# A change to a kernel

A Trainium2 kernel in Tile. Each change is traced through the code before it is run; then its result is given, and at the end why.

## The inputs

The reference program's inputs, by name, type and shape:

~~~text
L0_attn_x: float32 [16, 256, 128]
L0_attn_W_in: float32 [128, 256]
L0_attn_conv_x_w: float32 [4, 1, 128]
L0_attn_conv_x_b: float32 [128]
L0_attn_conv_z_w: float32 [4, 1, 128]
L0_attn_conv_z_b: float32 [128]
L0_attn_W_xdbl: float32 [128, 96]
L0_attn_W_dt: float32 [64, 128]
L0_attn_inv_dt: float32 [128]
L0_attn_D: float32 [128]
L0_attn_W_out: float32 [256, 128]
L0_attn_b_out: float32 [128]
L0_ffn_Wqkv: float32 [6, 128, 3072]
L0_ffn_q_scale: float32 [6, 64]
L0_ffn_k_scale: float32 [6, 64]
L0_ffn_Wo: float32 [6, 1024, 128]
L0_ffn_ln_g: float32 [6, 128]
L0_ffn_ln_b: float32 [6, 128]
L0_ffn_W1: float32 [6, 128, 682]
L0_ffn_b1: float32 [6, 682]
L0_ffn_W2: float32 [6, 341, 128]
L0_ffn_b2: float32 [6, 128]
~~~

## The kernel

This version passes the check below.

~~~python
from contextlib import ExitStack
import concourse.bass as bass
import concourse.tile as tile
from concourse import mybir
from concourse._compat import with_exitstack
from concourse.masks import make_identity
FP = mybir.dt.float32
BF = mybir.dt.bfloat16
I32 = mybir.dt.int32
AF = mybir.ActivationFunctionType
ALU = mybir.AluOpType
AX = mybir.AxisListType
B, L, DM = 16, 256, 128
NT = B * L
DEPTH = 6
H, DH, W = 16, 64, 32
NP = H // 2
DI = 341
CH = [(0, 128), (128, 128), (256, DI - 256)]
NS, DTR = 16, 64
G = 512
NG = NT // G
NB = L // 128
VW = DH + 1
@with_exitstack
def tile_kernel(ctx: ExitStack, tc: tile.TileContext, a, out):
    nc = tc.nc
    PSUM = bass.MemoryType.PSUM
    const = ctx.enter_context(tc.tile_pool(name="const", bufs=1))
    wts = ctx.enter_context(tc.tile_pool(name="wts", bufs=1))
    p = ctx.enter_context(tc.tile_pool(name="at", bufs=1))
    ff = ctx.enter_context(tc.tile_pool(name="ff", bufs=1))
    mb = ctx.enter_context(tc.tile_pool(name="mb", bufs=1))
    far = ctx.enter_context(tc.tile_pool(name="far", bufs=2, space=bass.MemoryType.DRAM))
    pst = ctx.enter_context(tc.tile_pool(name="pst", bufs=1, space=PSUM))
    psz = ctx.enter_context(tc.tile_pool(name="psz", bufs=2, space=PSUM))
    where = dict(q="b", k="b", v="c", qT="c", kT="a", s="c", w="b", av="a", o="a", h="cab")
    def pair(name, which):
        return pst.tile([128, 1024], FP, name=name, tag=which)
    def bank(name):
        return psz.tile([128, G], FP, name=name, tag="z")
    xT = const.tile([128, B, L + 1], FP, name="xT")
    nc.gpsimd.memset(xT[64:128, :, 0:1], 0.0)
    halves = ((slice(0, 64), 0), (slice(64, 128), 1))
    x_rows = a["x"].rearrange("(n p) d -> p n d", p=128)
    out_rows = out.rearrange("(n p) d -> p n d", p=128)
    ident = const.tile([128, 128], FP, name="ident")
    make_identity(nc, ident)
    mhalf = const.tile([128, 4], FP, name="mhalf")
    nc.gpsimd.memset(mhalf, -0.5)
    wqkv_of, wo_of, ffw_of, qks_of, tab_of = {}, {}, {}, {}, {}
    def load_wqkv(layer, i):
        w = wts.tile([128, H * DH], FP, name="wqkv", bufs=4)
        nc.sync.dma_start(out=w, in_=a["Wqkv"][layer, :, i * 1024 : (i + 1) * 1024])
        wqkv_of[layer, i] = w
    def load_qks(layer):
        qks = wts.tile([128, 4 * DH], FP, name="qks")
        nc.sync.dma_start(out=qks, in_=a["qks"][layer].partition_broadcast(128))
        qks_of[layer] = qks
    def load_first(g):
        xt = ff.tile([128, 4, DM], FP, name="first", bufs=2)
        nc.sync.dma_start(out=xt, in_=x_rows[:, 4 * g : 4 * g + 4, :])
        return xt
    first_rows = [load_first(0)]
    load_wqkv(0, 0)
    load_qks(0)
    load_wqkv(0, 1)
    first_rows.append(load_first(1))
    rot = const.tile([128, NB, 4, DH], FP, name="rot")
    nc.scalar.dma_start(out=rot, in_=a["rot"])
    mask_f = ff.tile([128, 3, 64], FP, name="mask_f", tag="gl", bufs=2)
    nc.scalar.dma_start(out=mask_f, in_=a["mask"])
    mp = const.tile([128, 5], FP, name="mp")
    w_in = ff.tile([128, 2 * DM], FP, name="w_in", tag="gl", bufs=2)
    taps = p.tile([128, 4, 2 * DM], FP, name="taps", tag="o")
    w_xd = const.tile([128, DTR + 2 * NS], FP, name="w_xd")
    w_dt = const.tile([DTR, DM], FP, name="w_dt")
    w_out = const.tile([128, 2, DM], FP, name="w_out")
    lnp = const.tile([128, 2, DEPTH], FP, name="lnp")
    b1 = const.tile([128, DEPTH, 6], FP, name="b1")
    b2 = const.tile([128, DEPTH], FP, name="b2")
    for to, what in (
        (taps, a["taps"].partition_broadcast(128)),
        (w_in, a["W_in"]),
        (mp, a["mp"]),
        (w_xd, a["W_xdbl"]),
        (w_dt, a["W_dt"]),
        (w_out, a["W_out"].rearrange("(c p) m -> p c m", p=128)),
        (lnp, a["ln"]),
        (b1, a["b1"]),
        (b2, a["b2"]),
    ):
        nc.sync.dma_start(out=to, in_=what)
    mask = const.tile([128, 3, 64], BF, name="mask")
    ident_h = const.tile([128, 128], BF, name="ident_h")
    w_conv = const.tile([128, 4, 2 * DM], FP, name="w_conv")
    twice = const.tile([128, 1], FP, name="twice")
    def make_constants():
        nc.vector.tensor_tensor(twice, mp[:, 2:3], mp[:, 2:3], ALU.add)
        nc.vector.tensor_copy(ident_h, ident)
        nc.vector.tensor_copy(mask, mask_f)
        nc.vector.tensor_tensor(
            w_conv, taps, w_in.unsqueeze(1).to_broadcast([128, 4, 2 * DM]), ALU.mult
        )
    def load_wo(layer):
        wo = wts.tile([128, NP, DM], FP, name="wo")
        nc.sync.dma_start(out=wo, in_=a["Wo"][layer].rearrange("(c p) m -> p c m", p=128))
        wo_of[layer] = wo
    def load_ffn_weights(layer):
        w1 = wts.tile([128, 2 * DI], FP, name="w1")
        nc.sync.dma_start(out=w1, in_=a["W1"][layer])
        w2 = wts.tile([128, 3, DM], FP, name="w2")
        for c, (c0, n) in enumerate(CH):
            nc.sync.dma_start(out=w2[0:n, c, :], in_=a["W2"][layer, c0 : c0 + n, :])
        ffw_of[layer] = w1, w2
    def make_tab(layer):
        tab = wts.tile([128, NB, 4 * DH], FP, name="tab", bufs=2)
        nc.vector.tensor_tensor(
            tab,
            rot.rearrange("p n f d -> p n (f d)"),
            qks_of[layer].unsqueeze(1).to_broadcast([128, NB, 4 * DH]),
            ALU.mult,
        )
        tab_of[layer] = tab
    def bn_rows(pool, mv, xt, which):
        for i in which:
            st = pool.tile([128, 6], FP, name="st", bufs=2)
            nc.vector.bn_stats(st, xt[:, i, :])
            nc.vector.bn_aggr(mv[:, i, :], st)
    def row_rstd(pool, mv):
        rstd = pool.tile([128, 4], FP, name="rstd", bufs=2)
        nc.gpsimd.tensor_scalar(rstd, mv[:, :, 1], 1e-5, None, ALU.add)
        nc.gpsimd.tensor_tensor(rstd, rstd, mhalf, ALU.pow)
        return rstd
    def row_stats(pool, xt):
        mv = pool.tile([128, 4, 2], FP, name="mv", bufs=2)
        bn_rows(pool, mv, xt, range(4))
        return mv, row_rstd(pool, mv)
    def normed(to, xt, mv, rstd):
        for i in range(4):
            nc.vector.tensor_scalar(
                to[:, i, :], xt[:, i, :], mv[:, i, 0:1], rstd[:, i : i + 1],
                ALU.subtract, ALU.mult,
            )
    def turned(xt, name):
        pt = bank(name)
        for i in range(4):
            nc.tensor.transpose(pt[:, i * 128 : (i + 1) * 128], xt[:, i, :], ident)
        return pt
    xn_of = {}
    def first_norm(g):
        if len(first_rows) <= g:
            first_rows.append(load_first(g))
        xt = first_rows[g]
        yield
        stats = row_stats(ff, xt)
        yield
        normed(xt, xt, *stats)
        yield
        pt = turned(xt, "pt1")
        xn_of[g] = far.tile([128, G], FP, name="xn", bufs=NG)
        for hh, o in halves:
            at = xT[hh, 2 * g : 2 * g + 2, o : o + L]
            nc.scalar.copy(at, pt[hh].rearrange("p (s t) -> p s t", s=2))
            nc.sync.dma_start(out=xn_of[g][hh].rearrange("p (s t) -> p s t", s=2), in_=at)
        yield
    pads = [const.tile([128, 2, L + 3], FP, name=f"pad{i}") for i in range(2)]
    for t in pads:
        nc.gpsimd.memset(t[:, :, 0:1], 0.0)
        nc.gpsimd.memset(t[:, :, L + 1 : L + 3], 0.0)
    s_of = {}
    def before_scan(g, to):
        pad = pads[g % 2]
        nc.sync.dma_start(
            out=pad[:, :, 1 : L + 1], in_=xn_of[g].rearrange("p (s t) -> p s t", s=2)
        )
        yield
        cvs = []
        for half in range(2):
            pz = bank("pz")
            for k in range(4):
                nc.tensor.matmul(
                    pz.rearrange("p (s t) -> p s t", s=2),
                    w_conv[:, k, half * 128 : (half + 1) * 128],
                    pad[:, :, k : k + L],
                    start=(k == 0),
                    stop=(k == 3),
                )
            cv = mb.tile([128, G], FP, name=f"cv{half}")
            nc.scalar.activation(cv, pz, AF.Identity, bias=mp[:, half : half + 1])
            cvs.append(cv)
            yield
        for cv in cvs:
            nc.scalar.activation(cv, cv, AF.Silu)
        u, z = cvs
        to["z"] = far.tile([128, G], FP, name="z")
        nc.sync.dma_start(out=to["z"], in_=z)
        yield
        pl = bank("pl")
        nc.tensor.matmul(pl[0 : DTR + 2 * NS], w_xd, u, start=True, stop=True)
        low = mb.tile([DTR + 2 * NS, G], FP, name="low", tag="w")
        nc.scalar.copy(low, pl[0 : DTR + 2 * NS])
        rows = to["rows"] = far.tile([2, NS, G], FP, name="rows")
        nc.sync.dma_start(
            out=rows.rearrange("r n t -> (r n) t"), in_=low[DTR : DTR + 2 * NS]
        )
        yield
        pd = bank("pd")
        nc.tensor.matmul(pd, w_dt, low[0:DTR], start=True, stop=True)
        delta = mb.tile([128, G], FP, name="v", bufs=2)
        nc.scalar.activation(delta, pd, AF.Softplus, bias=twice)
        yield
        du = mb.tile([128, G], FP, name="du", bufs=2)
        nc.vector.tensor_tensor(du, delta, u, ALU.mult)
        nc.gpsimd.memset(delta[:, L : L + 1], 1e30)
        y = mb.tile([128, G], FP, name="y", bufs=2)
        nc.vector.tensor_scalar_mul(y, u, mp[:, 3:4])
        to.update(delta=delta, du=du, y=y)
        yield
    of, bc, dA, hs = {}, {}, {}, {}
    now = [None, None]
    def bring():
        g, n = now
        if n + 2 < NS:
            bc[n + 2] = mb.tile([128, 2, G], FP, name="bc", bufs=3)
            nc.sync.dma_start(
                out=bc[n + 2], in_=of[g]["rows"][:, n + 2, :].partition_broadcast(128)
            )
        if n == NS - 1:
            of[g]["zt"] = mb.tile([128, G], FP, name="z", tag="w")
            nc.sync.dma_start(out=of[g]["zt"], in_=of[g]["z"])
    def weigh():
        g, n = now
        if 0 < n <= NS:
            y = of[g]["y"]
            nc.gpsimd.tensor_tensor(hs[n - 1], bc[n - 1][:, 1, :], hs[n - 1], ALU.mult)
            nc.gpsimd.tensor_tensor(y, y, hs[n - 1], ALU.add)
    def advance():
        g, n = now
        if 0 <= n < NS:
            hs[n] = mb.tile([128, G], FP, name="hs", bufs=2)
            nc.vector.tensor_tensor_scan(
                hs[n], dA[n], bc[n][:, 0, :], 0.0, ALU.mult, ALU.add
            )
    def decay():
        g, n = now
        if 0 <= n + 1 < NS:
            dA[n + 1] = mb.tile([128, G], FP, name="dA", bufs=2)
            nc.scalar.activation(dA[n + 1], of[g]["delta"], AF.Exp, scale=-float(n + 2))
    def drive():
        g, n = now
        if 0 <= n + 1 < NS:
            nc.gpsimd.tensor_tensor(
                bc[n + 1][:, 0, :], bc[n + 1][:, 0, :], of[g]["du"], ALU.mult
            )
    def put_out():
        g, n = now
        if n == NS + 1:
            y = of[g]["y"]
            po = bank("po")
            nc.tensor.matmul(po, w_out[:, 0, :], y, start=True, stop=False)
            nc.tensor.matmul(po, w_out[:, 1, :], of[g]["zt"], start=False, stop=True)
            nc.scalar.activation(y, po, AF.Identity, bias=mp[:, 4:5])
            s_of[g] = far.tile([128, G], FP, name="s", bufs=NG)
            nc.sync.dma_start(out=s_of[g], in_=y)
    def feed_forward(layer, g):
        if g == 0:
            load_ffn_weights(layer)
        w1, w2 = ffw_of[layer]
        yield
        yield
        pt = bank("pt1")
        for i in range(4):
            c0 = (i % NB) * 128
            nc.tensor.transpose(
                pt[:, i * 128 : (i + 1) * 128], xT[:, 2 * g + i // NB, c0 : c0 + 128], ident
            )
        pt = pt.rearrange("p (n d) -> p n d", n=4)
        stats = row_stats(ff, pt)
        yield
        xt = ff.tile([128, 4, DM], FP, name="xt")
        normed(xt, pt, *stats)
        yield
        yield
        pt = turned(xt, "pt1")
        xn = ff.tile([128, G], FP, name="xn")
        nc.scalar.activation(
            xn, pt, AF.Identity,
            bias=lnp[:, 1, layer : layer + 1], scale=lnp[:, 0, layer : layer + 1],
        )
        yield
        yield
        yield
        u = ff.tile([128, 3, G], FP, name="u")
        for c, (c0, n) in enumerate(CH):
            ph = pair("ph", where["h"][c])
            for i in range(2):
                nc.tensor.matmul(
                    ph[0:n, i * G : (i + 1) * G],
                    w1[:, i * DI + c0 : i * DI + c0 + n],
                    xn,
                    start=True,
                    stop=True,
                )
            gl = ff.tile([128, G], FP, name="gl", bufs=2)
            nc.scalar.activation(
                gl[0:n], ph[0:n, G : 2 * G], AF.Gelu, bias=b1[0:n, layer, 3 + c : 4 + c]
            )
            nc.vector.scalar_tensor_tensor(
                u[0:n, c, :],
                ph[0:n, 0:G],
                b1[0:n, layer, c : c + 1],
                gl[0:n],
                ALU.add,
                ALU.mult,
            )
        yield
        yield
        po = bank("po")
        for c, (c0, n) in enumerate(CH):
            nc.tensor.matmul(po, w2[0:n, c, :], u[0:n, c, :], start=(c == 0), stop=(c == 2))
        for hh, o in halves:
            res = xT[hh, 2 * g : 2 * g + 2, o : o + L]
            nc.vector.scalar_tensor_tensor(
                res,
                po[hh].rearrange("p (s t) -> p s t", s=2),
                b2[hh, layer : layer + 1],
                res,
                ALU.add,
                ALU.add,
            )
        if layer == DEPTH - 1:
            ending.append(g)
        yield
    def end(g):
        xr = ff.tile([128, 4, DM], FP, name="xr", tag="xt")
        nc.sync.dma_start(out=xr, in_=x_rows[:, 4 * g : 4 * g + 4, :])
        sT = ff.tile([128, G], FP, name="sT", tag="gl", bufs=2)
        nc.sync.dma_start(out=sT, in_=s_of[g])
        sg = ff.tile([128, 2, L], FP, name="xn")
        for hh, o in halves:
            nc.scalar.activation(sg[hh], xT[hh, 2 * g : 2 * g + 2, o : o + L], AF.Silu)
        sg = sg.rearrange("p s t -> p (s t)")
        nc.vector.tensor_tensor(sg, sg, sT, ALU.mult)
        pt = bank("pt1")
        for i in range(4):
            cc = slice(i * 128, (i + 1) * 128)
            nc.tensor.transpose(pt[:, cc], sg[:, cc], ident)
        nc.vector.tensor_tensor(xr, pt.rearrange("p (n d) -> p n d", n=4), xr, ALU.add)
        nc.sync.dma_start(out=out_rows[:, 4 * g : 4 * g + 4, :], in_=xr)
    BL = B * NB
    blocks = [dict(layer=n // BL, s=n % BL // NB, blk=n % NB) for n in range(DEPTH * BL)]
    vts = [const.tile([128, 2, NP, VW], FP, name=f"vt{i}") for i in range(NB)]
    v2s = [const.tile([128, 4, NP * VW], FP, name=f"v2{i}") for i in range(NB)]
    kTs = [const.tile([128, NP, W + L], FP, name=f"kT{i}") for i in range(2)]
    for t in vts:
        nc.gpsimd.memset(t[:, :, :, DH : DH + 1], 1.0)
    for o in (0, 64):
        nc.gpsimd.memset(v2s[0][o : o + W, 0, :], 0.0)
    for t in kTs:
        nc.gpsimd.memset(t[:, :, 0:W], 0.0)
    def product(n, i, pq):
        b = blocks[n]
        layer, s, blk = b["layer"], b["s"], b["blk"]
        wq = wqkv_of[layer, i]
        xb = xT[:, s, blk * 128 : (blk + 1) * 128]
        for c in range(2):
            cc = slice(c * 512, (c + 1) * 512)
            nc.tensor.matmul(pq[:, cc], xb, wq[:, cc], start=True, stop=True)
        if n % BL == BL - 1 and i < 2 and layer + 1 < DEPTH:
            load_wqkv(layer + 1, i + 1)
        return pq
    def project(n, i):
        blocks[n]["pq", i] = product(n, i, pair("pq", where["qk"[i] if n >= 3 else "qw"[i]]))
    def square(n, i):
        b = blocks[n]
        b["sq", i] = p.tile([128, 1024], FP, name="sq", bufs=2)
        nc.scalar.activation(b["sq", i], b["pq", i], AF.Square)
    def table(n, i, j):
        b = blocks[n]
        return tab_of[b["layer"]][:, b["blk"], (2 * i + j) * DH : (2 * i + j + 1) * DH]
    def rotate(n, i):
        b = blocks[n]
        t1 = b["qk", i] = p.tile([128, 1024], FP, name="t1", bufs=6)
        nc.vector.tensor_tensor(
            t1.rearrange("p (h d) -> p h d", h=H),
            b["pq", i].rearrange("p (h d) -> p h d", h=H),
            table(n, i, 0).unsqueeze(1).to_broadcast([128, H, DH]),
            ALU.mult,
        )
    def rotate2(n, i):
        b = blocks[n]
        t2 = b["t2", i] = p.tile([128, 1024], FP, name="t2", bufs=2)
        nc.vector.tensor_tensor(
            t2.rearrange("p (h f d) -> p h f d", h=H, f=2),
            b["pq", i].rearrange("p (h f d) -> p h f d", h=H, f=2)[:, :, ::-1, :],
            table(n, i, 1).rearrange("p (f d) -> p f d", f=2)
            .unsqueeze(1)
            .to_broadcast([128, H, 2, DH // 2]),
            ALU.mult,
        )
    def add(n, i):
        b = blocks[n]
        nc.gpsimd.dma_start(out=b["qk", i], in_=b["t2", i], accum_op=ALU.add)
    def values(n):
        blocks[n]["pv"] = product(n, 2, pair("pq", where["v"]))
    def hand_out(n):
        b = blocks[n]
        blk, pq = b["blk"], b["pv"]
        vt = vts[blk]
        nc.scalar.copy(
            vt[:, :, :, 0:DH].rearrange("p r c d -> p c r d"),
            pq.rearrange("p (c r d) -> p c r d", c=NP, r=2),
        )
        vt = vt.rearrange("p r c d -> p r (c d)")
        v2 = v2s[blk]
        for r in range(2):
            o = r * 64
            if blk:
                before = vts[blk - 1].rearrange("p r c d -> p r (c d)")
                nc.sync.dma_start(out=v2[o : o + W, 0, :], in_=before[96:128, r, :])
            nc.sync.dma_start(out=v2[o + W : o + 64, 0, :], in_=vt[0:W, r, :])
            for j in range(1, 4):
                nc.sync.dma_start(
                    out=v2[o : o + 64, j, :], in_=vt[W * (j - 1) : W * (j + 1), r, :]
                )
    def lengths(n, i):
        b = blocks[n]
        if i == 0:
            b["ss"] = blocks[n - 1]["ss"] if n % 2 else p.tile([128, 4 * H], FP, name="ss", bufs=2)
        j = 2 * (n % 2) + i
        nc.vector.tensor_reduce(
            b["ss"][:, j * H : (j + 1) * H],
            b["sq", i].rearrange("p (h d) -> p h d", h=H),
            AX.X,
            ALU.add,
        )
    def guess(n):
        ss = blocks[n]["ss"]
        nc.vector.tensor_scalar_max(ss, ss, 1e-24)
        y = p.tile([128, 4 * H], FP, name="y", bufs=2)
        yi = y.bitcast(I32)
        nc.vector.tensor_scalar(yi, ss.bitcast(I32), 1, None, ALU.logical_shift_right)
        nc.vector.tensor_scalar(yi, yi, -1.0, float(0x5F3759DF), ALU.mult, ALU.add)
        blocks[n - 1]["inv"] = blocks[n]["inv"] = y
    def refine(n):
        ss, y = blocks[n]["ss"], blocks[n]["inv"]
        t = p.tile([128, 4 * H], FP, name="t", bufs=2)
        for _ in range(3):
            nc.gpsimd.tensor_tensor(t, y, y, ALU.mult)
            nc.gpsimd.tensor_tensor(t, t, ss, ALU.mult)
            nc.gpsimd.tensor_scalar(t, t, -0.5, 1.5, ALU.mult, ALU.add)
            nc.gpsimd.tensor_tensor(y, y, t, ALU.mult)
    def scale(n, i):
        b = blocks[n]
        j = 2 * (n % 2) + i
        t3 = b["qk", i].rearrange("p (h d) -> p h d", h=H)
        nc.gpsimd.tensor_tensor(
            t3,
            t3,
            b["inv"][:, j * H : (j + 1) * H].unsqueeze(2).to_broadcast([128, H, DH]),
            ALU.mult,
        )
    def transposed(of, pt):
        for c in range(NP):
            cc = slice(c * 128, (c + 1) * 128)
            nc.tensor.transpose(pt[:, cc], of[:, cc], ident)
        return pt
    def evict(to, pt):
        nc.scalar.copy(to, pt.rearrange("p (c t) -> p c t", c=NP))
    def turn(n, i):
        b = blocks[n]
        b["pt", i] = transposed(b["qk", i], pair("pt", where[("qT", "kT")[i]]))
    def turned_q(n):
        b = blocks[n]
        b["qT"] = p.tile([128, NP, 128], FP, name="qT")
        evict(b["qT"], b["pt", 0])
    def turned_k(n):
        b = blocks[n]
        blk = b["blk"]
        b["kT"] = kTs[b["s"] % 2]
        evict(b["kT"][:, :, W + blk * 128 : W + (blk + 1) * 128], b["pt", 1])
    def score(n):
        b = blocks[n]
        blk, qT, kT = b["blk"], b["qT"], b["kT"]
        pscore = b["ps"] = pair("pscore", where["s"])
        sc4 = pscore.rearrange("p (r c k) -> p r c k", r=2, c=NP)
        for j in range(4):
            for r in range(2):
                jj, ii = slice(j * W, (j + 1) * W), slice((j + r) % 4 * W, ((j + r) % 4 + 1) * W)
                nc.tensor.matmul(
                    sc4[jj, r],
                    ident_h[ii, ii],
                    mask[ii, r if blk == 0 else 2, :].unsqueeze(1).to_broadcast([W, NP, 64]),
                    start=True,
                    stop=False,
                    skip_group_check=True,
                )
        for c in range(NP):
            for j in range(4):
                jj = slice(j * W, (j + 1) * W)
                k0 = blk * 128 + j * W
                for r in range(2):
                    rr = slice(r * 64, (r + 1) * 64)
                    nc.tensor.matmul(
                        sc4[jj, r, c, :],
                        qT[rr, c, jj],
                        kT[rr, c, k0 : k0 + 64],
                        start=False,
                        stop=True,
                        skip_group_check=True,
                    )
    def greatest(n):
        b = blocks[n]
        pscore = b["ps"]
        top = b["top"] = p.tile([128, 2, NP], FP, name="top", bufs=2)
        nc.vector.tensor_reduce(
            top.rearrange("p r c -> p (r c)"),
            pscore.rearrange("p (h k) -> p h k", h=H),
            AX.X,
            ALU.max,
        )
    def subtract(n):
        b = blocks[n]
        at = b["at"] = p.tile([128, 1024], FP, name="at")
        nc.vector.tensor_tensor(
            at.rearrange("p (c r k) -> p r c k", c=NP, r=2),
            b["ps"].rearrange("p (r c k) -> p r c k", r=2, c=NP),
            b["top"].unsqueeze(3).to_broadcast([128, 2, NP, 64]),
            ALU.subtract,
        )
    def soften(n):
        at = blocks[n]["at"]
        nc.scalar.activation(at, at, AF.Exp)
    def turn_weights(n):
        b = blocks[n]
        b["pt", 2] = transposed(b["at"], pair("pt", where["w"]))
    def turned_weights(n):
        b = blocks[n]
        b["aT"] = p.tile([128, NP, 128], FP, name="aT")
        evict(b["aT"], b["pt", 2])
    def attend(n):
        b = blocks[n]
        aT, v2 = b["aT"], v2s[b["blk"]]
        b["pav"] = pair("pav", where["av"]).rearrange("p (r x) -> p r x", r=2)[:, :, 0 : 7 * VW]
        b["pav"] = b["pav"].rearrange("p r (c d) -> p r c d", c=7)
        b["pav7"] = [bank("pav7") for r in range(2)]
        for c in (7, 0, 1, 2, 3, 4, 5, 6):
            for j in range(4):
                jj = slice(j * W, (j + 1) * W)
                for r in range(2):
                    rr = slice(r * 64, (r + 1) * 64)
                    nc.tensor.matmul(
                        b["pav7"][r][jj, 0:VW] if c == 7 else b["pav"][jj, r, c, :],
                        aT[rr, c, jj],
                        v2[rr, j, c * VW : (c + 1) * VW],
                        start=True,
                        stop=True,
                    )
    def divide_last(n):
        b = blocks[n]
        o = b["o"] = p.tile([128, 1024], FP, name="o")
        o4 = o.rearrange("p (c r d) -> p r c d", c=NP, r=2)
        den = b["den"] = p.tile([128, 2, NP], FP, name="den", bufs=2)
        for r in range(2):
            last = b["pav7"][r]
            nc.vector.reciprocal(den[:, r, 7:8], last[:, DH : DH + 1])
            nc.scalar.activation(o4[:, r, 7, :], last[:, 0:DH], AF.Copy, scale=den[:, r, 7:8])
    def divide(n):
        b = blocks[n]
        o4 = b["o"].rearrange("p (c r d) -> p r c d", c=NP, r=2)
        den = b["den"]
        nc.vector.reciprocal(den[:, :, 0:7].unsqueeze(3), b["pav"][:, :, :, DH : DH + 1])
        nc.vector.tensor_tensor(
            o4[:, :, 0:7, :],
            b["pav"][:, :, :, 0:DH],
            den[:, :, 0:7].unsqueeze(3).to_broadcast([128, 2, 7, DH]),
            ALU.mult,
        )
    def turn_out(n):
        b = blocks[n]
        if b["blk"] == 0:
            b["oT"] = p.tile([128, NP, L], FP, name="oT")
        else:
            b["oT"] = blocks[n - 1]["oT"]
        b["pt", 3] = transposed(b["o"], pair("pt", where["o"]))
    def turned_out(n):
        b = blocks[n]
        t0 = b["blk"] * 128
        evict(b["oT"][:, :, t0 : t0 + 128], b["pt", 3])
    def close(n):
        b = blocks[n]
        wo = wo_of[b["layer"]]
        pw = b["pw"] = bank("pw")
        for c in range(NP):
            nc.tensor.matmul(
                pw[:, 0:L],
                wo[:, c, :],
                b["oT"][:, c, :],
                start=(c == 0),
                stop=(c == NP - 1),
            )
    def residual(n):
        b = blocks[n]
        pw = b["pw"]
        for hh, o in halves:
            res = xT[hh, b["s"], o : o + L]
            nc.vector.tensor_tensor(res, pw[hh, 0:L], res, ALU.add)
        blocks[n - 1] = blocks[n] = None
        if n % BL == BL - 1 and b["layer"] + 1 < DEPTH:
            load_wo(b["layer"] + 1)
    feeds, ending = [], []
    def clock():
        for g in range(NG):
            while "y" not in of[g]:
                yield None, None
            if g + 1 < NG:
                preparing.append(before_scan(g + 1, of.setdefault(g + 1, {})))
            for n in range(-2, NS + 2):
                yield g, n
    preparing = [before_scan(0, of.setdefault(0, {}))]
    scan = clock()
    def prepare():
        next(preparing[-1], None)
    def state(part):
        if now[1] is not None:
            part()
    def norms_on():
        for one in norms[1:]:
            next(one, None)
    def feed():
        if feeds:
            try:
                next(feeds[0])
            except StopIteration:
                feeds.pop(0)
    order = (
        (turn_weights, 0),
        (lengths, 3, 1),
        (guess, 3),
        (feed, None),
        (feed, None),
        (turned_weights, 0),
        (score, 1),
        (project, 4, 0),
        (square, 4, 0),
        (greatest, 1),
        (subtract, 1),
        (refine, 3),
        (attend, 0),
        (divide_last, 0),
        (values, 1),
        (soften, 1),
        (scale, 2, 0),
        (rotate, 4, 0),
        (rotate2, 4, 0),
        (prepare, None),
        (hand_out, 1),
        (divide, 0),
        (scale, 2, 1),
        (lengths, 4, 0),
        (state, None, drive),
        (norms_on, None),
        (project, 4, 1),
        (turn_out, 0),
        (square, 4, 1),
        (rotate, 4, 1),
        (turned_out, 0),
        (add, 4, 0),
        (rotate2, 4, 1),
        (feed, None),
        (turn, 2, 0),
        (state, None, decay),
        (turned_q, 2),
        (state, None, bring),
        (turn, 2, 1),
        (state, None, weigh),
        (close, 0),
        (state, None, put_out),
        (state, None, advance),
        (residual, 0),
        (turned_k, 2),
        (add, 4, 1),
    )
    last = DEPTH * BL - 1
    with tc.manual_schedule():
        norms = [first_norm(0), first_norm(1)]
        for _ in norms[0]:
            pass
        make_constants()
        make_tab(0)
        load_wqkv(0, 2)
        load_wo(0)
        for n in range(-4, last + 1):
            for g in range(2, NG):
                if n == 3 * g - 9:
                    norms.append(first_norm(g))
            layer = n // BL + 1
            if 0 < layer < DEPTH:
                if n % BL == BL // 2:
                    load_wqkv(layer, 0)
                    load_qks(layer)
                elif n % BL == BL // 2 + 4:
                    make_tab(layer)
            now[:] = next(scan, (None, None))
            for step, ahead, *args in order:
                if step in (guess, refine, close, residual) and (n + ahead) % 2 == 0:
                    continue
                if ahead is None:
                    step(*args)
                elif 0 <= n + ahead <= last:
                    step(n + ahead, *args)
            if ending:
                end(ending.pop(0))
            if n >= 0 and n % 4 == 3:
                feeds.append(feed_forward(n // BL, n % BL // 4))
        while feeds:
            feed()
        for g in ending:
            end(g)
def _constants():
    import numpy as np
    f = np.float32
    row, key = np.arange(128)[:, None] % W, np.arange(64)[None, :]
    seen = (key >= row) & (key <= row + W)
    first = seen & ((np.arange(128)[:, None] >= W) | (key >= W))
    mask = np.stack([first, np.roll(first, W, 0), seen], 1)
    mask = np.where(mask, f(0), f(-1e30)).astype(f)
    half = np.arange(0, DH, 2, dtype=f)
    inv_freq = f(1) / f(10000) ** (half / f(DH))
    t = np.arange(L, dtype=f)
    freqs = t[:, None] * inv_freq[None, :]
    freqs = np.concatenate([freqs, freqs], -1)
    base = (half + f(0.4 * DH)) / f(1.4 * DH)
    power = (t - f(L // 2)) / f(W // 2)
    scale = base[None, :] ** power[:, None]
    scale = np.concatenate([scale, scale], -1)
    cos, sin = np.cos(freqs), np.sin(freqs)
    sin = np.concatenate([-sin[:, : DH // 2], sin[:, DH // 2 :]], -1)
    inv = f(1) / scale
    inv = f(8) * inv
    rot = np.stack([cos * scale, sin * scale, cos * inv, sin * inv], 1).astype(f)
    rot = rot.reshape(NB, 128, 4, DH).transpose(1, 0, 2, 3)
    return np.ascontiguousarray(mask), np.ascontiguousarray(rot)
def _laid_out(i):
    import numpy as np
    def n(name):
        return np.asarray(i[name])
    mask, rot = _constants()
    qs, ks = n("L0_ffn_q_scale"), n("L0_ffn_k_scale")
    def halves_swapped(s):
        return np.concatenate([s[:, DH // 2 :], s[:, : DH // 2]], -1)
    b1 = np.zeros((128, DEPTH, 6), np.float32)
    for part in range(2):
        for c, (c0, m) in enumerate(CH):
            at = part * DI + c0
            b1[:m, :, 3 * part + c] = n("L0_ffn_b1")[:, at : at + m].T
    taps = np.concatenate([n(f"L0_attn_conv_{k}_w")[:, 0, :] for k in "xz"], 1)
    mp = [n(f"L0_attn_{k}")[:, None] for k in ("conv_x_b", "conv_z_b", "inv_dt", "D", "b_out")]
    arrays = {
        "x": n("L0_attn_x").reshape(NT, DM),
        "W_in": n("L0_attn_W_in"),
        "W_xdbl": n("L0_attn_W_xdbl"),
        "W_dt": n("L0_attn_W_dt"),
        "W_out": n("L0_attn_W_out"),
        "taps": taps,
        "mp": np.concatenate(mp, 1),
        "Wqkv": n("L0_ffn_Wqkv"),
        "Wo": n("L0_ffn_Wo"),
        "W1": n("L0_ffn_W1"),
        "W2": n("L0_ffn_W2"),
        "qks": np.concatenate([qs, halves_swapped(qs), ks, halves_swapped(ks)], 1),
        "ln": np.stack([n("L0_ffn_ln_g").T, n("L0_ffn_ln_b").T], 1),
        "b1": b1,
        "b2": n("L0_ffn_b2").T,
        "mask": mask,
        "rot": rot,
    }
    return {k: np.ascontiguousarray(v) for k, v in arrays.items()}
def kernel(**inputs):
    import concourse.bacc as bacc
    from concourse.bass_utils import run_bass_kernel_spmd as run
    nc = bacc.Bacc("TRN2", target_bir_lowering=False, num_devices=1, dynamic_dma_scratch_size=512)
    arrays = _laid_out(inputs)
    aps = {
        k: nc.dram_tensor(f"in_{k}", v.shape, mybir.dt.from_np(v.dtype), kind="ExternalInput").ap()
        for k, v in arrays.items()
    }
    out = nc.dram_tensor("out", (NT, DM), FP, kind="ExternalOutput").ap()
    with tile.TileContext(nc) as tc:
        tile_kernel(tc, aps, out)
    r = run(nc, [{f"in_{k}": v for k, v in arrays.items()}], core_ids=[0])
    return r.results[0]["out"].reshape(B, L, DM)
~~~

## The check

Each version is built for the chip and then run in the instruction-level simulator with its race detector on. The run must end, and the outputs must be finite and agree with the reference within bounds. A version can fail by a data race, a semaphore race, a deadlock, NaN or inf, wrong values, a read of memory that it has not written, or a refusal by the build. The simulator fills memory that was never written with NaN and refuses most reads of bytes that still belong to an earlier tile. Tile gives a tile its slot at its first write; tiles of one tag take their slots in the order in which the code first writes them, while other ready work may be reordered; a deadlock over slots is found when the kernel is built.

## Change 1, to the kernel above

~~~diff
--- before.py
+++ after.py
@@ -21,7 +21,6 @@
 G = 512
 NG = NT // G
 NB = L // 128
-VW = DH + 1
 @with_exitstack
 def tile_kernel(ctx: ExitStack, tc: tile.TileContext, a, out):
     nc = tc.nc
@@ -34,12 +33,14 @@
     far = ctx.enter_context(tc.tile_pool(name="far", bufs=2, space=bass.MemoryType.DRAM))
     pst = ctx.enter_context(tc.tile_pool(name="pst", bufs=1, space=PSUM))
     psz = ctx.enter_context(tc.tile_pool(name="psz", bufs=2, space=PSUM))
-    where = dict(q="b", k="b", v="c", qT="c", kT="a", s="c", w="b", av="a", o="a", h="cab")
+    where = dict(m="a", z1="a", z2="c", q="b", k="b", v="c", qT="c", kT="a", s="c", w="b", av="a", o="a", h="cab")
     def pair(name, which):
         return pst.tile([128, 1024], FP, name=name, tag=which)
     def bank(name):
         return psz.tile([128, G], FP, name=name, tag="z")
-    xT = const.tile([128, B, L + 1], FP, name="xT")
+    xflat = const.tile([128, W + B * (L + 1)], FP, name="xT")
+    xT = xflat[:, W:].rearrange("p (b t) -> p b t", b=B)
+    nc.gpsimd.memset(xflat[:, 0:W], 0.0)
     nc.gpsimd.memset(xT[64:128, :, 0:1], 0.0)
     halves = ((slice(0, 64), 0), (slice(64, 128), 1))
     x_rows = a["x"].rearrange("(n p) d -> p n d", p=128)
@@ -48,11 +49,11 @@
     make_identity(nc, ident)
     mhalf = const.tile([128, 4], FP, name="mhalf")
     nc.gpsimd.memset(mhalf, -0.5)
-    wqkv_of, wo_of, ffw_of, qks_of, tab_of = {}, {}, {}, {}, {}
-    def load_wqkv(layer, i):
-        w = wts.tile([128, H * DH], FP, name="wqkv", bufs=4)
-        nc.sync.dma_start(out=w, in_=a["Wqkv"][layer, :, i * 1024 : (i + 1) * 1024])
-        wqkv_of[layer, i] = w
+    wqk_of, wvo_of, mix_of, ffw_of, qks_of, tab_of = {}, {}, {}, {}, {}, {}
+    def load_wqk(layer, i):
+        w = wts.tile([128, H * DH], FP, name="wqk", bufs=4)
+        nc.sync.dma_start(out=w, in_=a["Wqk"][layer, :, i * 1024 : (i + 1) * 1024])
+        wqk_of[layer, i] = w
     def load_qks(layer):
         qks = wts.tile([128, 4 * DH], FP, name="qks")
         nc.sync.dma_start(out=qks, in_=a["qks"][layer].partition_broadcast(128))
@@ -62,9 +63,9 @@
         nc.sync.dma_start(out=xt, in_=x_rows[:, 4 * g : 4 * g + 4, :])
         return xt
     first_rows = [load_first(0)]
-    load_wqkv(0, 0)
+    load_wqk(0, 0)
     load_qks(0)
-    load_wqkv(0, 1)
+    load_wqk(0, 1)
     first_rows.append(load_first(1))
     rot = const.tile([128, NB, 4, DH], FP, name="rot")
     nc.scalar.dma_start(out=rot, in_=a["rot"])
@@ -72,7 +73,7 @@
     nc.scalar.dma_start(out=mask_f, in_=a["mask"])
     mp = const.tile([128, 5], FP, name="mp")
     w_in = ff.tile([128, 2 * DM], FP, name="w_in", tag="gl", bufs=2)
-    taps = p.tile([128, 4, 2 * DM], FP, name="taps", tag="o")
+    taps = p.tile([128, 4, 2 * DM], FP, name="taps", tag="at", bufs=2)
     w_xd = const.tile([128, DTR + 2 * NS], FP, name="w_xd")
     w_dt = const.tile([DTR, DM], FP, name="w_dt")
     w_out = const.tile([128, 2, DM], FP, name="w_out")
@@ -102,10 +103,13 @@
         nc.vector.tensor_tensor(
             w_conv, taps, w_in.unsqueeze(1).to_broadcast([128, 4, 2 * DM]), ALU.mult
         )
-    def load_wo(layer):
-        wo = wts.tile([128, NP, DM], FP, name="wo")
-        nc.sync.dma_start(out=wo, in_=a["Wo"][layer].rearrange("(c p) m -> p c m", p=128))
-        wo_of[layer] = wo
+    def load_wvo(layer):
+        two = []
+        for name in ("WvT", "Wo"):
+            w = wts.tile([128, NP, DM], FP, name=name)
+            nc.sync.dma_start(out=w, in_=a[name][layer].rearrange("(c p) m -> p c m", p=128))
+            two.append(w)
+        wvo_of[layer] = two
     def load_ffn_weights(layer):
         w1 = wts.tile([128, 2 * DI], FP, name="w1")
         nc.sync.dma_start(out=w1, in_=a["W1"][layer])
@@ -350,28 +354,31 @@
         nc.sync.dma_start(out=out_rows[:, 4 * g : 4 * g + 4, :], in_=xr)
     BL = B * NB
     blocks = [dict(layer=n // BL, s=n % BL // NB, blk=n % NB) for n in range(DEPTH * BL)]
-    vts = [const.tile([128, 2, NP, VW], FP, name=f"vt{i}") for i in range(NB)]
-    v2s = [const.tile([128, 4, NP * VW], FP, name=f"v2{i}") for i in range(NB)]
     kTs = [const.tile([128, NP, W + L], FP, name=f"kT{i}") for i in range(2)]
-    for t in vts:
-        nc.gpsimd.memset(t[:, :, :, DH : DH + 1], 1.0)
-    for o in (0, 64):
-        nc.gpsimd.memset(v2s[0][o : o + W, 0, :], 0.0)
     for t in kTs:
         nc.gpsimd.memset(t[:, :, 0:W], 0.0)
-    def product(n, i, pq):
-        b = blocks[n]
-        layer, s, blk = b["layer"], b["s"], b["blk"]
-        wq = wqkv_of[layer, i]
-        xb = xT[:, s, blk * 128 : (blk + 1) * 128]
+    def mix(half):
+        n = now_at[0]
+        if n < 0 or n % BL:
+            return
+        layer = n // BL
+        wvT, wo = wvo_of[layer]
+        if half == 0:
+            mix_of[layer] = wts.tile([128, 2, NP, DM], FP, name="mix")
+        pm = pair("pm", where["m"]).rearrange("p (r c m) -> p r c m", r=2, c=4)
+        for i in range(4):
+            for r in range(2):
+                rr, c = slice(r * 64, (r + 1) * 64), 4 * half + i
+                nc.tensor.matmul(pm[:, r, i, :], wvT[rr, c, :], wo[rr, c, :], start=True, stop=True)
+        nc.scalar.copy(mix_of[layer][:, :, 4 * half : 4 * half + 4, :], pm)
+    def project(n, i):
+        b = blocks[n]
+        wq = wqk_of[b["layer"], i]
+        pq = b["pq", i] = pair("pq", where["qk"[i] if n >= 3 else "qw"[i]])
+        xb = xT[:, b["s"], b["blk"] * 128 : (b["blk"] + 1) * 128]
         for c in range(2):
             cc = slice(c * 512, (c + 1) * 512)
             nc.tensor.matmul(pq[:, cc], xb, wq[:, cc], start=True, stop=True)
-        if n % BL == BL - 1 and i < 2 and layer + 1 < DEPTH:
-            load_wqkv(layer + 1, i + 1)
-        return pq
-    def project(n, i):
-        blocks[n]["pq", i] = product(n, i, pair("pq", where["qk"[i] if n >= 3 else "qw"[i]]))
     def square(n, i):
         b = blocks[n]
         b["sq", i] = p.tile([128, 1024], FP, name="sq", bufs=2)
@@ -402,28 +409,16 @@
     def add(n, i):
         b = blocks[n]
         nc.gpsimd.dma_start(out=b["qk", i], in_=b["t2", i], accum_op=ALU.add)
-    def values(n):
-        blocks[n]["pv"] = product(n, 2, pair("pq", where["v"]))
-    def hand_out(n):
-        b = blocks[n]
-        blk, pq = b["blk"], b["pv"]
-        vt = vts[blk]
-        nc.scalar.copy(
-            vt[:, :, :, 0:DH].rearrange("p r c d -> p c r d"),
-            pq.rearrange("p (c r d) -> p c r d", c=NP, r=2),
-        )
-        vt = vt.rearrange("p r c d -> p r (c d)")
-        v2 = v2s[blk]
-        for r in range(2):
-            o = r * 64
-            if blk:
-                before = vts[blk - 1].rearrange("p r c d -> p r (c d)")
-                nc.sync.dma_start(out=v2[o : o + W, 0, :], in_=before[96:128, r, :])
-            nc.sync.dma_start(out=v2[o + W : o + 64, 0, :], in_=vt[0:W, r, :])
-            for j in range(1, 4):
-                nc.sync.dma_start(
-                    out=v2[o : o + 64, j, :], in_=vt[W * (j - 1) : W * (j + 1), r, :]
-                )
+    def windows(n):
+        b = blocks[n]
+        px = bank("px")
+        c0 = W + b["s"] * (L + 1) + b["blk"] * 128
+        for i in range(2):
+            nc.tensor.transpose(
+                px[:, i * 128 : (i + 1) * 128], xflat[:, c0 - i * W : c0 - i * W + 128], ident
+            )
+        b["xw"] = p.tile([128, 2, DM], FP, name="xw", bufs=2)
+        nc.scalar.copy(b["xw"].rearrange("p i d -> p (i d)"), px[:, 0:256])
     def lengths(n, i):
         b = blocks[n]
         if i == 0:
@@ -522,83 +517,70 @@
         )
     def subtract(n):
         b = blocks[n]
-        at = b["at"] = p.tile([128, 1024], FP, name="at")
+        at = b["at"] = p.tile([128, 1024], FP, name="at", bufs=2)
         nc.vector.tensor_tensor(
-            at.rearrange("p (c r k) -> p r c k", c=NP, r=2),
-            b["ps"].rearrange("p (r c k) -> p r c k", r=2, c=NP),
-            b["top"].unsqueeze(3).to_broadcast([128, 2, NP, 64]),
+            at.rearrange("p (f h k) -> p h f k", f=2, h=H),
+            b["ps"].rearrange("p (h f k) -> p h f k", h=H, f=2),
+            b["top"].rearrange("p r c -> p (r c)").unsqueeze(2).unsqueeze(3)
+            .to_broadcast([128, H, 2, W]),
             ALU.subtract,
         )
     def soften(n):
         at = blocks[n]["at"]
         nc.scalar.activation(at, at, AF.Exp)
-    def turn_weights(n):
-        b = blocks[n]
-        b["pt", 2] = transposed(b["at"], pair("pt", where["w"]))
-    def turned_weights(n):
-        b = blocks[n]
-        b["aT"] = p.tile([128, NP, 128], FP, name="aT")
-        evict(b["aT"], b["pt", 2])
+    def sums(n):
+        b = blocks[n]
+        den = b["den"] = p.tile([128, H], FP, name="den", bufs=2)
+        nc.vector.tensor_reduce(
+            den, b["at"].rearrange("p (f h k) -> p h f k", f=2, h=H), AX.XY, ALU.add
+        )
+        nc.vector.reciprocal(den, den)
+    def share(n):
+        b = blocks[n]
+        at = b["at"].rearrange("p (f h k) -> p f h k", f=2, h=H)
+        nc.gpsimd.tensor_tensor(
+            at, at, b["den"].unsqueeze(1).unsqueeze(3).to_broadcast([128, 2, H, W]), ALU.mult
+        )
+    def swap(n):
+        b = blocks[n]
+        b["aT"] = p.tile([128, 2, H * W], FP, name="aT")
+        nc.vector.transpose(b["aT"].rearrange("p f x -> p (f x)"), b["at"])
     def attend(n):
         b = blocks[n]
-        aT, v2 = b["aT"], v2s[b["blk"]]
-        b["pav"] = pair("pav", where["av"]).rearrange("p (r x) -> p r x", r=2)[:, :, 0 : 7 * VW]
-        b["pav"] = b["pav"].rearrange("p r (c d) -> p r c d", c=7)
-        b["pav7"] = [bank("pav7") for r in range(2)]
-        for c in (7, 0, 1, 2, 3, 4, 5, 6):
+        aT, xw = b["aT"], b["xw"]
+        b["pz"] = [pair("pz", where["z1"]), pair("pz", where["z2"])]
+        for f in (1, 0):
             for j in range(4):
                 jj = slice(j * W, (j + 1) * W)
-                for r in range(2):
-                    rr = slice(r * 64, (r + 1) * 64)
-                    nc.tensor.matmul(
-                        b["pav7"][r][jj, 0:VW] if c == 7 else b["pav"][jj, r, c, :],
-                        aT[rr, c, jj],
-                        v2[rr, j, c * VW : (c + 1) * VW],
-                        start=True,
-                        stop=True,
-                    )
-    def divide_last(n):
-        b = blocks[n]
-        o = b["o"] = p.tile([128, 1024], FP, name="o")
-        o4 = o.rearrange("p (c r d) -> p r c d", c=NP, r=2)
-        den = b["den"] = p.tile([128, 2, NP], FP, name="den", bufs=2)
-        for r in range(2):
-            last = b["pav7"][r]
-            nc.vector.reciprocal(den[:, r, 7:8], last[:, DH : DH + 1])
-            nc.scalar.activation(o4[:, r, 7, :], last[:, 0:DH], AF.Copy, scale=den[:, r, 7:8])
-    def divide(n):
-        b = blocks[n]
-        o4 = b["o"].rearrange("p (c r d) -> p r c d", c=NP, r=2)
-        den = b["den"]
-        nc.vector.reciprocal(den[:, :, 0:7].unsqueeze(3), b["pav"][:, :, :, DH : DH + 1])
-        nc.vector.tensor_tensor(
-            o4[:, :, 0:7, :],
-            b["pav"][:, :, :, 0:DH],
-            den[:, :, 0:7].unsqueeze(3).to_broadcast([128, 2, 7, DH]),
-            ALU.mult,
-        )
-    def turn_out(n):
-        b = blocks[n]
-        if b["blk"] == 0:
-            b["oT"] = p.tile([128, NP, L], FP, name="oT")
-        else:
-            b["oT"] = blocks[n - 1]["oT"]
-        b["pt", 3] = transposed(b["o"], pair("pt", where["o"]))
-    def turned_out(n):
-        b = blocks[n]
-        t0 = b["blk"] * 128
-        evict(b["oT"][:, :, t0 : t0 + 128], b["pt", 3])
+                lone = j == 0 and b["blk"] == 0
+                if f == 0 and lone:
+                    continue
+                nc.tensor.matmul(
+                    b["pz"][j // 2][:, j % 2 * 512 : (j % 2 + 1) * 512],
+                    xw[jj, 1 - f, :],
+                    aT[jj, f, :],
+                    start=(f == 1),
+                    stop=(f == 0 or lone),
+                )
+    def keep(n, i):
+        b = blocks[n]
+        if i == 0:
+            if b["blk"] == 0:
+                b["z"] = p.tile([128, H, L], FP, name="z")
+            else:
+                b["z"] = blocks[n - 1]["z"]
+        t0 = b["blk"] * 128 + i * 2 * W
+        nc.scalar.copy(
+            b["z"][:, :, t0 : t0 + 2 * W].rearrange("p h (j q) -> p j h q", j=2),
+            b["pz"][i].rearrange("p (j h q) -> p j h q", j=2, h=H),
+        )
     def close(n):
         b = blocks[n]
-        wo = wo_of[b["layer"]]
+        mixed = mix_of[b["layer"]].rearrange("p r c m -> p (r c) m")
         pw = b["pw"] = bank("pw")
-        for c in range(NP):
+        for h in range(H):
             nc.tensor.matmul(
-                pw[:, 0:L],
-                wo[:, c, :],
-                b["oT"][:, c, :],
-                start=(c == 0),
-                stop=(c == NP - 1),
+                pw[:, 0:L], mixed[:, h, :], b["z"][:, h, :], start=(h == 0), stop=(h == H - 1)
             )
     def residual(n):
         b = blocks[n]
@@ -607,9 +589,8 @@
             res = xT[hh, b["s"], o : o + L]
             nc.vector.tensor_tensor(res, pw[hh, 0:L], res, ALU.add)
         blocks[n - 1] = blocks[n] = None
-        if n % BL == BL - 1 and b["layer"] + 1 < DEPTH:
-            load_wo(b["layer"] + 1)
     feeds, ending = [], []
+    now_at = [0]
     def clock():
         for g in range(NG):
             while "y" not in of[g]:
@@ -635,37 +616,37 @@
             except StopIteration:
                 feeds.pop(0)
     order = (
-        (turn_weights, 0),
         (lengths, 3, 1),
         (guess, 3),
         (feed, None),
         (feed, None),
-        (turned_weights, 0),
+        (mix, None, 0),
+        (share, 0),
+        (windows, 0),
         (score, 1),
         (project, 4, 0),
         (square, 4, 0),
         (greatest, 1),
         (subtract, 1),
         (refine, 3),
+        (swap, 0),
         (attend, 0),
-        (divide_last, 0),
-        (values, 1),
+        (mix, None, 1),
+        (keep, 0, 0),
         (soften, 1),
         (scale, 2, 0),
         (rotate, 4, 0),
         (rotate2, 4, 0),
         (prepare, None),
-        (hand_out, 1),
-        (divide, 0),
+        (keep, 0, 1),
         (scale, 2, 1),
         (lengths, 4, 0),
         (state, None, drive),
         (norms_on, None),
         (project, 4, 1),
-        (turn_out, 0),
+        (sums, 1),
         (square, 4, 1),
         (rotate, 4, 1),
-        (turned_out, 0),
         (add, 4, 0),
         (rotate2, 4, 1),
         (feed, None),
@@ -689,19 +670,22 @@
             pass
         make_constants()
         make_tab(0)
-        load_wqkv(0, 2)
-        load_wo(0)
+        load_wvo(0)
         for n in range(-4, last + 1):
             for g in range(2, NG):
                 if n == 3 * g - 9:
                     norms.append(first_norm(g))
             layer = n // BL + 1
+            now_at[0] = n
             if 0 < layer < DEPTH:
                 if n % BL == BL // 2:
-                    load_wqkv(layer, 0)
+                    load_wqk(layer, 0)
                     load_qks(layer)
+                elif n % BL == BL // 2 + 2:
+                    load_wqk(layer, 1)
                 elif n % BL == BL // 2 + 4:
                     make_tab(layer)
+                    load_wvo(layer)
             now[:] = next(scan, (None, None))
             for step, ahead, *args in order:
                 if step in (guess, refine, close, residual) and (n + ahead) % 2 == 0:
@@ -765,7 +749,8 @@
         "W_out": n("L0_attn_W_out"),
         "taps": taps,
         "mp": np.concatenate(mp, 1),
-        "Wqkv": n("L0_ffn_Wqkv"),
+        "Wqk": n("L0_ffn_Wqkv")[:, :, 0 : 2 * H * DH],
+        "WvT": n("L0_ffn_Wqkv")[:, :, 2 * H * DH :].transpose(0, 2, 1),
         "Wo": n("L0_ffn_Wo"),
         "W1": n("L0_ffn_W1"),
         "W2": n("L0_ffn_W2"),
~~~

### Trace

1. The diff, hunk by hunk.
- `VW` is removed. `where` gains `m="a"`, `z1="a"`, `z2="c"`. `pst` has `bufs=1`, so tags a, b and c hold one two-bank slot each; `psz` has two one-bank slots.
- `xT` becomes a view of `xflat`, with W = 32 zeroed columns in front.
- `load_wqkv` becomes `load_wqk`; `taps` moves from tag `o` to tag `at` with two slots; `load_wvo` loads `WvT` and `Wo`.
- `vts`, `v2s`, `product`, `values` and `hand_out` go. `mix(half)` and `windows` come.
- `subtract` writes `at` as (f h k). `sums`, `share`, `swap`, the new `attend`, `keep` and the new `close` replace the turned weights and the divides.
- `order`, the prefetch points and the host arrays `Wqk` and `WvT` follow.

2. Space. Bytes removed per partition: vts 8320, v2s 16640, o 4096, oT 8192, total 37248. Bytes added: xflat 128, WvT 4096, mix 8192, a second `at` 4096, xw 2048, z 16384, total 34944. The footprint shrinks, and PSUM stays at 6 + 2 banks. Closed.

3. Head order. `score` writes sc4 as (r c k), so h = 8r + c. `subtract` reads `(h f k)` and `top` as (r c), which is the same order. `mix` keeps (r c), and `close` reads `p (r c) m`. `WvT` viewed as `(c p) m`, with p = 64r + d, gives head 2c + r, which matches `Wo` and the q/k pairing. The product `wvT.T @ wo` is Wv_h·Wo_h with the input dim on partitions, which suits `lhsT` in `close`. Closed.

4. Is `swap` right? The Trainium skill's VectorE page says that the DVE transpose works on independent 32×32 blocks. Block (j, f, h) of `at` holds q by k; transposed in place, it gives `aT[32j+k, f, 32h+q]`. `attend` takes K = 32 rows `jj` of `xw` and `aT`. f = 1 (keys 32..63 of the window) uses `xw[:, 0]`, the own group; f = 0 uses `xw[:, 1]`, shifted by 32. For blk 0, j 0, f = 0 is skipped and f = 1 has both start and stop. Closed.

5. Do row tiles collide in a bank? In `attend`, j selects both the row tile and the bank: `b["pz"][j // 2][:, j % 2 * 512 : ...]`, so there are four banks for four row tiles. In `mix`, r = 0 fills the first 512 columns and r = 1 the second, one bank each. Each bank in `attend` is opened once with start and closed by f = 0 in the same row tile. Closed.

6. Tag a through iteration n = 0, in code order. At the end of n = -1, `turn(1,1)` takes a and `turned_k(1)` reads it; a is free. At n = 0:
- `mix(0)`: pm takes a, and `nc.scalar.copy(mix_of...)` reads it at once; a is free.
- `score(1)` takes c; `greatest` and `subtract` read it; c is free.
- `project(4,0)` takes b, held until `rotate2(4,0)`.
- `attend(0)`: `pair("pz", where["z1"])` takes a and z2 takes c.
- `mix(1)`: `if n < 0 or n % BL: return` does not return, since 0 % 32 = 0. Its `pair("pm", where["m"])` asks for a.
- `keep(0, 0)`: the only reader of pz[0].

Tag a has one slot, and pz[0] holds it until `keep(0,0)` has read it, but `mix(1)` comes first.

7. Can it resolve? The first matmul of `mix(1)` needs slot a, so it waits for `keep(0,0)`. `keep(0,0)` is a `nc.scalar.copy`. In front of it in the code, on the same engine, stands `nc.scalar.copy(mix_of[layer][:, :, 4:8, :], pm)`, which waits for those matmuls. The PSUM page of the Trainium skill calls the ScalarE queue strict FIFO. The cycle is PE mix matmul → release of pz[0] → ACT `keep` → ACT `mix` copy → PE mix matmul. It breaks only if the ACT copy of `keep` is moved ahead of the mix copy. The loop runs under `with tc.manual_schedule():`, whose name says that the order is the written one; its body is not printed.

8. How do the other PSUM users sit? The `ph` segment of `feed_forward` is the ninth, so it falls in the third `feed` of an iteration, after `rotate2(4,1)`. There `keep(0,1)` has freed c, `keep(0,0)` a and `rotate2` b. `turn(2,0)` on c is read by `turned_q` before any further c, and `turn(2,1)` on a is read by `turned_k`. `px` is copied at once. Only `mix(1)` takes a slot whose reader comes later.

9. SBUF lifetimes. `at(n+1)` is written while `at(n)` awaits `swap`; two slots suffice. `taps` is done in `make_constants`. z is rewritten at the next even block, after `close` of the odd one. `load_wvo(1)` at n = 20 follows the last use in `mix`. `load_wqk(1, 0/1)` at 16 and 18 precedes `project` at n = 28. `den` from `sums(1)` is read by `share` one iteration later, and `sums` stands after `soften`. Closed.

10. Who writes the columns that `windows` reads? For s = 0, blk = 0, i = 1 the slice starts at 0, where the zeros lie. For s = 1, blk = 0 it is columns 257..384 of `xflat`. Column 288 = 32 + 256 is t = 256 of sample 0. Partitions 64..127 get it through o = 1. Partitions 0..63 have o = 0 and write t = 0..255 only, and the memsets reach only `xflat[:, 0:W]` and `xT[64:128, :, 0:1]`. Column 288 of the lower half is never written, and the transpose reads NaN there at n = 2. The column belongs in row 31 of `xw[:, 1]`; `attend` skips that row group for blk 0, but the read itself is of unwritten memory.

11. Weighing. Two faults stand. The slot cycle on tag a is met first: it lies at n = 0, and a deadlock over slots is found at the build, before any simulation. It depends on `manual_schedule` keeping the written ACT order. If that order could be relaxed, the unwritten lower half of column t = 256 would be read at n = 2 on every schedule. The forecast is a deadlock between `mix(1)` and `keep(0,0)`.

Verdict before the run: it deadlocks (chance of passing: 4 in 100).

### Result

The version deadlocked.

~~~text
DeadlockException: Deadlock detected!
Tile pm_608 (needed by I-609, InstMatmult from kernel.py::372) is waiting for a slot of tag 'a' of pool 'pst' (bufs=1); all of that tag's slots are held by pz_599.
If the tiles on a line above must be live at the same time, raise bufs= for their tag or give some of them another tag.
  line 775, in kernel: with tile.TileContext(nc) as tc:
~~~

## Trying a fix

Steps 6 and 7 found it: pm_608, wanted by matmul I-609, is the tile of `mix(1)`; pz_599, holding tag a's one slot, is `pz[0]` of `attend(0)`, still awaiting `keep(0, 0)`. Step 10 found a second fault, the unwritten lower-half column, mended here too.

~~~diff
--- before.py
+++ after.py
@@ -43,4 +43,5 @@
     nc.gpsimd.memset(xflat[:, 0:W], 0.0)
     nc.gpsimd.memset(xT[64:128, :, 0:1], 0.0)
+    nc.gpsimd.memset(xT[0:64, :, L : L + 1], 0.0)
     halves = ((slice(0, 64), 0), (slice(64, 128), 1))
     x_rows = a["x"].rearrange("(n p) d -> p n d", p=128)
@@ -632,6 +633,6 @@
         (swap, 0),
         (attend, 0),
+        (keep, 0, 0),
         (mix, None, 1),
-        (keep, 0, 0),
         (soften, 1),
         (scale, 2, 0),
~~~

`keep(0, 0)` now reads `pz[0]` before `mix(1)` asks for tag a, and `mix(1)` copies its tile at once; `close` first needs the mix at n = 1. The memset writes t = 256 on partitions 0..63, which no other line writes. Neither edit adds space. What remains is the first simulation of the new attention path: the block transpose, the row-tiled matmuls and the strided reads. The traced layouts agree, so a pass is likely. Chance of passing: 85 in 100.

The patched version passed the check.

The build now gets past the slots and the values pass in the simulator; the patched version was not run on a chip. The patch cures the slot cycle and keeps the whole change, giving up only the place of `mix(1)` ahead of `keep(0, 0)`. By the code, directly behind `mix(0)` would also do. No run tested the memset alone, so the need for it rests on the code.

## Why change 1 failed

A tile keeps its tag's only slot until its last reader is done, so in a written order no step may ask for that tag between the writer and that reader if work that waits for the new tile stands in front of that reader on its engine. This comes from the check and the message. The deadlock shows that the copy of `keep` was not moved ahead; that the written order held it back is inferred, since the body of `manual_schedule` is not printed. Before the change, tag `a` went from `attend` to `divide` with no step between them that asked for it.

The second fault has its own rule: what is transposed and then copied must be written bytes, even where the result is skipped. On partitions 0..63 the old code read only t = 0..255 of each sample, so the unwritten lower half of t = 256 was never touched. The shifted slice of `windows` crosses it.

On a chip. The build stops while the instructions are being ordered, so no program exists and nothing reaches a chip.

The trace in hindsight. The forecast was right. Step 6 decided it: "Tag a has one slot, and pz[0] holds it until `keep(0,0)` has read it". Step 7 closed the cycle.

Step 5 is false in "Each bank in `attend` is opened once with start and closed by f = 0": for `blk` 0, j 0 the f = 0 matmul is skipped and f = 1 closes by `lone`, as step 4 had said.

Step 7 guessed the ACT order from the name of `manual_schedule`; the result fits the guess. Step 10's second fault, column 288 of the lower half, was never reached, so no run shows its failure. The patched version lacks it: `nc.gpsimd.memset(xT[0:64, :, L : L + 1], 0.0)` writes those bytes.

To carry over. When a new step is placed in a hand-written order and borrows a tag with `bufs=1`, check at that place whether the slot is held by a tile whose reader comes later in the same order. Run the check on the iteration in which the conditional step really fires.
